# A change to a kernel

A Trainium2 kernel in raw Bass. Each change is traced through the code before it is run; then its result is given, and at the end why.

## The inputs

The reference program's inputs, by name, type and shape:

~~~text
x: float32 [4, 256, 128]
ctx_1024: float32 [4, 1601, 128]
L0_xattn_Wk: float32 [128, 128]
L0_xattn_Wv: float32 [128, 128]
L0_xattn_bv: float32 [128]
L0_xattn_Wq: float32 [128, 128]
L0_xattn_bq: float32 [128]
L0_xattn_Wo: float32 [128, 128]
L0_xattn_bo: float32 [128]
L0_ffn_router_w: float32 [128, 4]
L0_ffn_router_b: float32 [4]
L0_ffn_w1: float32 [4, 128, 512]
L0_ffn_w3: float32 [4, 128, 512]
L0_ffn_w2: float32 [4, 512, 128]
~~~

## The kernel

This version passes the check below. Parts that the changes do not touch are left out, as marked.

~~~python
import concourse.bass as bass
from concourse import mybir
from contextlib import ExitStack
F32 = mybir.dt.float32
F32R = mybir.dt.float32r
ALU = mybir.AluOpType
ACT = mybir.ActivationFunctionType
AXX = mybir.AxisListType.X
def xattn_moe_program(nc, x, ctx, ctxT, front, small, w1, w3, w2, out):
    B, S, D = x.shape
    KC = ctx.shape[1]
    E, _, F = w1.shape
    P = 128
    NJ = S // P
    NT = B * NJ
    FULL = KC // P
    TAIL = KC - FULL * P
    NCH = FULL + 1
# ... lines 19 to 24 stand in the diff
    TPH = HT // P
    BPH = B // HALVES
    FC = F // P
    UNITS = HALVES * E * FC
    LAST = UNITS - FC
    BANK = 512
# ... lines 31 to 33 left out
    CTX_SLOTS = B - 1
# ... lines 35 to 45 left out
    def group_chunks(g):
        return range(4 * g, min(4 * g + 4, NCH))
# ... lines 48 to 50 left out
    with stack:
        def sb(name, shape, dt=F32):
            return stack.enter_context(nc.sbuf_tensor(name, shape, dt))
        def ps(name, cols):
            return stack.enter_context(nc.psum_tensor(name, [P, cols], F32))
        def sem(name):
            return stack.enter_context(nc.semaphore(name))
        x_sb = sb("x_sb", [P, NT, D])
        x_bias = sb("x_bias", [P, NT, D])
# ... lines 60 to 62 left out
        ctx_sb = sb("ctx_sb", [P, CTX_SLOTS, NCH, D])
        ctxT_raw = sb("ctxT_raw", [P, KPAD])
        ctxT_hi = sb("ctxT_hi", [P, 2, KPAD], F32R)
        ctxT_lo = sb("ctxT_lo", [P, 2, KPAD], F32R)
# ... lines 67 to 75 stand in the diff
        pcT = sb("pcT", [P, S])
# ... lines 77 to 83 stand in the diff
        x0T = front_sb[:, 2 * D + 2:2 * D + 2 + P]
        wq_sum, sum_bias = front_sb[:, 2 * D:2 * D + 1], front_sb[:, 2 * D:2 * D + 2]
        wv_sb, woT, bo_sb = small_sb[:, 0:D], small_sb[:, D:2 * D], small_sb[0:1, 2 * D:3 * D]
        rw_sb, rb_sb = small_sb[:, 3 * D:3 * D + E], small_sb[:, 3 * D + E:3 * D + 2 * E]
        bv_sb = small_sb[:, 3 * D + 2 * E:3 * D + 2 * E + 1]
        qk_w = sb("qk_w", [P, D])
# ... lines 90 to 95 stand in the diff
        raw_max = sb("raw_max", [P, 1])
        half_power = sb("half_power", [P, 1])
# ... lines 98 to 110 left out
        euler = sb("euler", [P, TPH * E])
        below = sb("below", [P, E, E])
        logits = sb("logits", [P, NT, E])
        top = sb("top", [P, TPH])
        shifted = sb("shifted", [P, TPH, E])
        ex = sb("ex", [P, TPH, E])
        greater = sb("greater", [P, TPH, E, E])
        equal = sb("equal", [P, TPH, E, E])
        beaten = sb("beaten", [P, TPH, E, E])
        rank = sb("rank", [P, TPH, E])
        kept = sb("kept", [P, TPH, E])
# ... lines 122 to 132 stand in the diff
        act_a = probs[:, 0, 0:2 * HT].rearrange("p (n t) -> p n t", t=HT)
        gated = probs[:, 1, 0:2 * HT].rearrange("p (n t) -> p n t", t=HT)
        h_hi = probsT_hi[:, 0, :, :].rearrange("p c q -> p (c q)")[:, 0:3 * HT].rearrange("p (n t) -> p n t", t=HT)
        h_lo = probsT_lo[:, 0, :, :].rearrange("p c q -> p (c q)")[:, 0:3 * HT].rearrange("p (n t) -> p n t", t=HT)
# ... lines 137 to 146 stand in the diff
        def whole_columns(lo, hi):
            part = lo // SPLIT_A
# ... lines 149 to 152 left out
        acc = [side[:, 2 * BANK:3 * BANK], side[:, 3 * BANK:4 * BANK]]
# ... lines 154 to 156 left out
        batch1_xn1T_ps = scores[:, 2 * BANK:2 * BANK + S]
        a_ps = [scores[:, 0:HT], scores[:, 512:512 + HT]]
        b_ps = [scores[:, 1024:1024 + HT], scores[:, 1536:1536 + HT]]
# ... lines 160 to 171 left out
        ctx_loaded = [(sem(f"ctx_first{b}"), sem(f"ctx_rest{b}")) for b in range(B)]
        raw_loaded = [sem(f"raw_loaded{r}") for r in range(RAW)]
        gates_out = sem("gates_out")
        rows_loaded = [sem(f"rows_loaded{h}") for h in range(HALVES)]
# ... lines 176 to 181 left out
        dve_took = sem("dve_took")
# ... lines 183 to 186 left out
        pv_done = sem("pv_done")
# ... lines 188 to 193 left out
        shift_ready, ex_ready, gates_ready = sem("shift_ready"), sem("ex_ready"), sem("gates_ready")
        wh_ready, wl_ready, wl_late = sem("wh_ready"), sem("wl_ready"), sem("wl_late")
# ... lines 196 to 202 stand in the diff
        READERS = {"out_bias": "A", "vo_w": "A", "xn1T": "A", "q": "Q", "probsT_both": "D", "probsT": "A", "probsT_split": "AD",
                   "attn": "D", "xn2T": "AD", "logits": "D", "gates": "A", "x2T": "D", "last_y": "D"}
# ... lines 205 to 208 left out
            move = SHIFT if lo >= SPLIT_A else 0
            return side[:, lo + move:hi + move]
# ... lines 211 to 217 stand in the diff
            if b == 1:
                slots += [("vo_w",), ("out_bias",)]
            if b >= 2:
                slots += [("attn", b - 2)]
            if b >= 3:
                slots += [("logits", b - 3)]
            if b < B:
                tile = [probs_slot(2 * b, g) for g in range(NG)]
                if b == 1:
                    slots += tile + [("xn1T", b + 1), ("q", b + 1)]
                elif b + 1 < B:
# ... lines 229 to 233 left out
        late = {2: [("logits", 2), ("attn", 3)], 3: [("gates", 0)], 7: [("xn2T", 3)], 9: [("logits", 3)],
# ... lines 235 to 238 left out
        place = {s: n for n, s in enumerate(slots)}
        banks = []
        for n in range(len(slots)):
            usable = (0, 1, 2, 3) if n < place[("vo_w",)] else (0, 1, 3) if n < place[("xn2T", B - 2)] else (0, 1)
            banks.append(max(usable, key=lambda k: banks[::-1].index(k) if k in banks else len(slots) - k))
        def bank(s):
            return (transit + acc)[banks[place[s]]]
        def before(n):
            return max((m for m in range(n) if banks[m] == banks[n]), default=None)
        def takes(s, reader):
            return sum(reader in READERS[k[0]] for k in slots[:place[s] + 1])
        def lows(n):
            return sum((m in LOW_ON_DVE) == (n in LOW_ON_DVE) for m in range(n + 1))
        def takings(k, i=None):
            whole = k + k // E * (BPH - 1)
            return whole + 1 + ((BPH - 1 if k % E == E - 1 else 0) if i is None else i)
        BATCH_COLUMNS = [slice(i * S, (i + 1) * S) for i in range(BPH)]
        last_y = [acc[0][:, 0:S], bank(("last_y",))[:, 0:S]]
        def last_part(n, h):
            m = BPH * (n - LAST) + h
            return m // FC, m % FC
# ... lines 260 to 265 stand in the diff
            xv = x.rearrange("b (p j) d -> p b j d", j=NJ)
            xs = x_sb[:, :, :].rearrange("p (b j) d -> p b j d", j=NJ)
            def load_ctxT(b):
                if b >= 2:
                    sp.wait_ge(ctxT_split, 2 * (b - 1))
                sp.dma_start(ctxT_raw[:, 0:SPLIT_A], ctxT[b, :, 0:SPLIT_A]).then_inc(raw_first, 16)
                sp.dma_start(ctxT_raw[:, SPLIT_A:KPAD], ctxT[b, :, SPLIT_A:KPAD]).then_inc(raw_rest, 16)
            def load_ctx(b):
                if b >= CTX_SLOTS:
                    sp.wait_ge(pv_done, b - CTX_SLOTS + 1)
                keys = ctx[b, 0:FULL * P, :].rearrange("(p c) d -> p c d", c=FULL)
                sp.dma_start(ctx_sb[:, b % CTX_SLOTS, 0:8, :], keys[:, 0:8, :]).then_inc(ctx_loaded[b][0], 16)
                sp.dma_start(ctx_sb[:, b % CTX_SLOTS, 8:FULL, :], keys[:, 8:FULL, :]).then_inc(ctx_loaded[b][1], 16)
                sp.dma_start(ctx_sb[0:TAIL, b % CTX_SLOTS, FULL, :], ctx[b, FULL * P:KC, :]).then_inc(ctx_loaded[b][1], 16)
            sp.dma_start(xs[:, 0], xv[:, 0]).then_inc(x0_loaded, 16)
            sp.dma_start(front_sb[:, :], front).then_inc(front_loaded, 16)
            sp.dma_start(xs[:, 1], xv[:, 1]).then_inc(x1_loaded, 16)
            for i, (lo, hi) in enumerate(((0, BANK), (BANK, SPLIT_A), (SPLIT_A, KPAD))):
# ... lines 284 to 290 left out
            def load_piece(k):
# ... lines 292 to 294 left out
                elif k >= RAW:
                    sp.wait_ge(wl_ready, k - RAW + 1)
                src = (w1[e], w3[e], w2[e].rearrange("(c p) d -> p c d", p=P))[which]
                dst = w_raw[:, k % RAW, :]
                if which == 2:
                    dst = dst.rearrange("p (c d) -> p c d", d=D)
                sp.dma_start(dst, src).then_inc(raw_loaded[k % RAW], 16)
            def spread_gates(half):
                sp.wait_ge(act_took, takes(("gates", half), "A"))
                sp.dma_start(gates_dram[half].rearrange("e t p -> (e t) p"), gatesT[:, half, :]).then_inc(gates_out, 16)
                sp.wait_ge(gates_out, 16 * (half + 1))
                rows = gates_dram[half].rearrange("(o e) t p -> o (e t p)", o=1).broadcast_to([P, E * HT])
                sp.dma_start(gate_rows[:, half].rearrange("p e t -> p (e t)"), rows).then_inc(rows_loaded[half], 16)
# ... lines 308 to 318 left out
            for b in range(B):
                sp.wait_ge(y_ready, b + 1)
                sp.dma_start(out[b], y_sb[:, b * S:(b + 1) * S]).then_inc(stored, 16)
            sp.wait_ge(stored, 16 * B)
        @block.gpsimd
        def _(pool):
# ... lines 325 to 327 left out
            def normalise(ln, dst, tiles, rstd_sem, count, out_sem):
                pool.wait_ge(rstd_sem, count)
                for j in range(NJ):
                    nc.gpsimd.tensor_scalar(dst[:, j, :], tiles[:, j, :], mean_var[:, ln, j, 0:1],
                                            rstd[:, ln, j:j + 1], ALU.subtract, ALU.mult).then_inc(out_sem, 1)
# ... lines 333 to 341 left out
            def ln2(b):
                rstd_of(1, var2_ready, rstd2_ready, b + 1)
# ... lines 344 to 359 stand in the diff
                nc.gpsimd.tensor_copy(ctxT_hi[:, b % 2, lo:hi], ctxT_raw[:, lo:hi]).then_inc(ctxT_high, 1)
                ctxT_low(b, i)
            def ctxT_low(b, *parts):
                for i in parts:
                    lo, hi = ((0, SPLIT_A), (SPLIT_A, KPAD))[i]
                    pool.wait_ge(ctxT_high, 2 * (b - 1) + i + 1)
                    nc.gpsimd.tensor_tensor(ctxT_lo[:, b % 2, lo:hi], ctxT_raw[:, lo:hi], ctxT_hi[:, b % 2, lo:hi].bitcast(F32),
                                            ALU.subtract).then_inc(ctxT_split, 1)
            def weight_low(k):
                pool.wait_ge(wh_ready, k + 1)
                e, which = k // 3, k % 3
                nc.gpsimd.tensor_tensor(w_lo[:, e, which, :], w_raw[:, k % RAW, :],
                                        w_hi[:, e, which, :].bitcast(F32), ALU.subtract).then_inc(wl_ready, 1)
# ... lines 373 to 376 left out
            def router_halves():
# ... lines 378 to 381 left out
                pool.wait_ge(pool_step, 6)
# ... lines 383 to 389 stand in the diff
            def bias_x(b):
                if b == 0:
                    pool.wait_ge(act_took, takes(("out_bias",), "A"))
# ... lines 393 to 396 left out
                tiles = slice(NJ * b, NJ * (b + 1))
                nc.gpsimd.tensor_tensor(x_bias[:, tiles, :], x_sb[:, tiles, :],
# ... lines 399 to 413 left out
            nc.gpsimd.memset(ones_row[:, :], 1.0).then_inc(consts_ready, 1)
            nc.gpsimd.affine_select(out=below[:, :, :], in_=below[:, :, :], compare_op=ALU.is_ge, fill=1.0, base=0,
                                    pattern=[[-1, E], [1, E]], channel_multiplier=0).then_inc(consts_ready, 1)
# ... lines 417 to 423 stand in the diff
                    ln2(b - 2)
# ... lines 425 to 428 left out
                elif b + 1 < B:
                    ctxT_low(b + 1, 0, 1)
                for k in BESIDE[b]:
                    weight_low(k)
# ... lines 433 to 439 stand in the diff
                if n >= 3:
                    pool.wait_ge(y_done, n - 2)
                nc.gpsimd.tensor_tensor(h_lo[:, n % 3, :], h_f[n % 3], h_hi[:, n % 3, :].bitcast(F32),
                                        ALU.subtract).then_inc(hl_done, 1)
# ... lines 444 to 458 left out
        def _(act):
            def take(s):
                act.wait_ge(filled, place[s] + 1)
            def copy(dst, src, s):
                nc.scalar.activation(dst, src, ACT.Copy).then_inc(act_took, 1)
            def take_xn1T(b):
                s = ("xn1T", b)
                take(s)
                copy(xn1T[:, :], bank(s)[:, 0:S], s)
            def take_q(b):
                s = ("q", b)
                take(s)
                nc.scalar.activation(q_hi[:, b % 2, :], bank(s)[:, 0:S], ACT.Identity,
                                     bias=q_bias[:, 0:1]).then_inc(q_rounded, 1)
            def take_probsT(t, g):
                s = probs_slot(t, g)
# ... lines 475 to 482 stand in the diff
                    act.wait_ge(max_ready, t + 1)
                    if t >= 2:
                        act.wait_ge(filled, place[probs_slot(t - 2, groups_of(t - 2)[-1])] + 1)
# ... lines 486 to 489 left out
            def exp_pieces(t, first_done):
                act.wait_ge(max_ready, t + 1)
                for i, done in enumerate((first_done, exped)):
                    c = slice(i * BANK, (i + 1) * BANK)
                    columns = score_columns if t else first_columns
                    nc.scalar.activation(probs[:, t, c], columns(i * BANK, (i + 1) * BANK), ACT.Exp, bias=neg_max[:, t:t + 1],
                                         scale=1.0 if t else first_rstd[:, :],
                                         accum_out=exp_sum[:, t, 2 * i:2 * i + 1]).then_inc(done, 1)
# ... lines 498 to 501 left out
            def take_pc(b):
                act.wait_ge(pv_done, b + 1)
# ... lines 504 to 509 stand in the diff
                copy(xn2T_hi[:, b * S:(b + 1) * S], bank(s)[:, 0:S], s)
            def take_gates(half):
                s = ("gates", half)
                take(s)
                copy(gatesT[:, half, :], bank(s)[0:TPH * E, 0:P], s)
            def weight_high(k):
                e, which = k // 3, k % 3
                act.wait_ge(raw_loaded[k % RAW], 16 * (k // RAW + 1))
                nc.scalar.activation(w_hi[:, e, which, :], w_raw[:, k % RAW, :], ACT.Copy).then_inc(wh_ready, 1)
            nc.scalar.preload_act_table(ACT.Exp)
            act.wait_ge(qk_made, 1)
            nc.scalar.activation(qk_w[:, :], qk_ps, ACT.Copy, scale=SCALE).then_inc(qk_ready, 1)
            act.wait_ge(sum_bias_made, 1)
            nc.scalar.activation(sum_bias_row[:, :], sum_bias_ps, ACT.Copy, scale=SCALE).then_inc(sum_bias_ready, 1)
            act.wait_ge(row_made, 1)
            nc.scalar.activation(mean_std_row, mean_std_ps, ACT.Copy).then_inc(row_ready, 1)
            act.wait_ge(q_made, 1)
            nc.scalar.activation(q_whole[:, 0:P], q_ps[0], ACT.Copy).then_inc(q_first_ready, 1)
            act.wait_ge(q_bias_made, 1)
            nc.scalar.activation(q_bias[:, :], q_bias_ps, ACT.Copy, scale=SCALE).then_inc(q_bias_ready, 1)
            act.wait_ge(q_bias_ready, 1)
            act.wait_ge(q_made, 2)
            nc.scalar.activation(q_whole[:, P:S], q_ps[1], ACT.Identity, bias=q_bias[:, 0:1]).then_inc(q_rounded, 1)
            act.wait_ge(xn1T_batch1, 1)
            nc.scalar.activation(xn1T[:, :], batch1_xn1T_ps, ACT.Copy).then_inc(xn1T_batch1_ready, 1)
# ... lines 535 to 537 left out
            for g in range(SPLIT_G, NG):
                take_probsT(0, g)
            for b in range(1, B):
# ... lines 541 to 543 left out
                if b == 1:
                    take(("vo_w",))
# ... lines 546 to 551 stand in the diff
                        take_xn1T(b + 1)
                    if g == 1:
# ... lines 554 to 563 left out
                    take_xn2T(b - 2)
                exp_half(2 * b + 1, 0)
# ... lines 566 to 576 stand in the diff
                    act.wait_ge(h_done, n - 1)
                nc.scalar.activation(act_a[:, n % 2, :], a_ps[n % 2], ACT.Silu).then_inc(silu_done, 1)
            def high(n):
# ... lines 580 to 582 left out
                nc.scalar.activation(h_hi[:, n % 3, :], h_f[n % 3], ACT.Copy).then_inc(hh_done, 1)
# ... lines 584 to 587 left out
            high(0)
            high(1)
            take_pc(B - 1)
            take_xn2T(B - 2)
            for n in range(2, UNITS - 1):
# ... lines 593 to 595 left out
                high(n)
                if n == 24:
                    act.wait_ge(x_times_gate, 1)
                    act.wait_ge(scored, 2 * NT)
                    nc.scalar.activation(xg_hi, x_gated, ACT.Copy).then_inc(xg_high, 1)
# ... lines 601 to 611 left out
            for i, c in enumerate(BATCH_COLUMNS):
                act.wait_ge(h_done, UNITS + i)
                nc.scalar.activation(h_hi[:, n % 3, c], h_f[n % 3][:, c], ACT.Copy).then_inc(hh_done, 1)
        @block.vector
        def _(dve):
# ... lines 617 to 633 left out
            def normalise(ln, dst, tiles, sem_in, count, sem_out):
                dve.wait_ge(sem_in, count)
                for j in range(NJ):
                    nc.vector.tensor_scalar(dst[:, j, :], tiles[:, j, :], mean_var[:, ln, j, 0:1],
                                            rstd[:, ln, j:j + 1], ALU.subtract, ALU.mult).then_inc(sem_out, 1)
# ... lines 639 to 650 left out
            def normalise_second():
                dve.wait_ge(second_rstd, 1)
                nc.vector.tensor_scalar(xn1[:, 1, :], x_sb[:, 1, :], mean_rstd[:, 0:1], mean_rstd[:, 1:2],
                                        ALU.subtract, ALU.mult).then_inc(second_normed, 1)
# ... lines 655 to 661 left out
            def ctxT_round(b):
                dve.wait_ge(scored, 2 * NJ * (b - 1))
                for i, (lo, hi) in enumerate(((0, SPLIT_A), (SPLIT_A, KPAD))):
                    dve.wait_ge((raw_first, raw_rest)[i], 16 * b)
                    nc.vector.tensor_copy(ctxT_hi[:, b % 2, lo:hi], ctxT_raw[:, lo:hi]).then_inc(ctxT_high, 1)
# ... lines 667 to 696 left out
            def denominators(b):
                dve.wait_ge(exped, 4 * (b + 1))
                t = slice(NJ * b, NJ * (b + 1))
                then(nc.vector.tensor_reduce(denom[:, t], exp_sum[:, t, 0:3 if b == 0 else 2], AXX, ALU.add))
                then(nc.vector.reciprocal(rdenom[:, t], denom[:, t]))
            def probs_both(t, g):
                s = probs_slot(t, g)
                dve.wait_ge(filled, place[s] + 1)
                b, j = t // NJ, t % NJ
                at = (slice(None), b % 2, slice(4 * g, 4 * g + 4), slice(j * P, (j + 1) * P))
                src = bank(s)[:, 0:4 * P].rearrange("p (c q) -> p c q", q=P)
                then(nc.vector.tensor_copy(probsT_hi[at], src))
                nc.vector.tensor_tensor(probsT_lo[at], src, probsT_hi[at].bitcast(F32), ALU.subtract).then_inc(dve_took, 1)
            def probs_low(t, g):
# ... lines 711 to 719 stand in the diff
                                               q_hi[:, b % 2, :].bitcast(F32), ALU.add,
                                               ALU.subtract).then_inc(q_split, 1)
            def weight_low_late(k):
                e, which = k // 3, k % 3
                dve.wait_ge(wh_ready, k + 1)
                nc.vector.tensor_tensor(w_lo[:, e, which, :], w_raw[:, k % RAW, :],
                                        w_hi[:, e, which, :].bitcast(F32), ALU.subtract).then_inc(wl_late, 1)
            def add_attn(b):
                s = ("attn", b)
# ... lines 729 to 731 left out
                for j in range(NJ):
                    t = NJ * b + j
                    ins = nc.vector.scalar_tensor_tensor(x2[:, t, :], bank(s)[:, j * P:(j + 1) * P], rdenom[:, t:t + 1],
                                                         x_bias[:, t, :], ALU.mult, ALU.add)
                    if j == NJ - 1:
                        ins.then_inc(dve_took, 1)
                dve.wait_ge(dve_took, takes(s, "D"))
# ... lines 739 to 749 left out
            def xn2T_low(b):
                s = ("xn2T", b)
                dve.wait_ge(act_took, takes(s, "A"))
                c = slice(b * S, (b + 1) * S)
                nc.vector.tensor_tensor(xn2T_lo[:, c], bank(s)[:, 0:S], xn2T_hi[:, c].bitcast(F32),
                                        ALU.subtract).then_inc(dve_took, 1)
            def take_logits(b):
# ... lines 757 to 762 left out
                nc.vector.tensor_tensor(lg, lg, parts[:, :, 1, :], ALU.add).then_inc(dve_took, 1)
                dve.wait_ge(dve_took, takes(s, "D"))
            def half_logits(half):
                return logits[:, half * TPH:(half + 1) * TPH, :]
            def shift_logits(half):
                lg = half_logits(half)
                then(nc.vector.tensor_reduce(top[:, :], lg, AXX, ALU.max))
                nc.vector.tensor_tensor(shifted[:, :, :], lg,
                                        top[:, :].rearrange("p (t o) -> p t o", o=1).broadcast_to([P, TPH, E]),
                                        ALU.subtract).then_inc(shift_ready, 1)
            def compare_logits(half):
                lg = half_logits(half)
                as_j = lg.rearrange("p t (o j) -> p t o j", o=1).broadcast_to([P, TPH, E, E])
                as_e = lg.rearrange("p t (e o) -> p t e o", o=1).broadcast_to([P, TPH, E, E])
                nc.vector.tensor_tensor(greater[:, :, :, :], as_j, as_e, ALU.is_gt)
                then(nc.vector.tensor_tensor(equal[:, :, :, :], as_j, as_e, ALU.is_equal))
            def rank_experts(half):
                then(nc.vector.tensor_tensor(equal[:, :, :, :], equal[:, :, :, :],
                                             below[:, :, :].rearrange("p (o e) j -> p o e j", o=1)
                                             .broadcast_to([P, TPH, E, E]), ALU.mult))
                then(nc.vector.tensor_tensor(beaten[:, :, :, :], greater[:, :, :, :], equal[:, :, :, :], ALU.add))
                then(nc.vector.tensor_reduce(rank[:, :, :], beaten[:, :, :, :], AXX, ALU.add))
            def make_gates(half):
# ... lines 786 to 789 left out
                nc.vector.tensor_tensor(gates[:, :, :].rearrange("p e t -> p t e"), kept[:, :, :],
                                        rkept[:, :].rearrange("p (t o) -> p t o", o=1).broadcast_to([P, TPH, E]),
# ... lines 792 to 804 left out
            probs_both(0, 0)
            probs_both(0, 1)
# ... lines 807 to 813 stand in the diff
                if b >= 2:
                    maxima(2 * b)
                if b == 2:
                    ctxT_round(b + 1)
                if b >= 2:
# ... lines 819 to 825 stand in the diff
                    xn2T_low(b - 2)
# ... lines 827 to 832 left out
            def combine(k):
# ... lines 834 to 837 left out
                dst = moeT[:, :] if e == 0 else gated[:, k % 2, :]
                if e < E - 1:
                    nc.vector.tensor_tensor(dst, acc[(k + 1) % 2][:, 0:HT], gate_rows[:, half, e, :], ALU.mult).then_inc(y_taken, 1)
                    if e:
                        dve.wait_ge(y_taken, takings(k, 0))
                        then(nc.vector.tensor_tensor(moeT[:, :], moeT[:, :], dst, ALU.add))
                    return
                for i, c in enumerate(BATCH_COLUMNS):
                    nc.vector.tensor_tensor(dst[:, c], acc[(k + 1) % 2][:, c], gate_rows[:, half, e, c],
                                            ALU.mult).then_inc(y_taken, 1)
                for i, c in enumerate(BATCH_COLUMNS):
                    dve.wait_ge(y_taken, takings(k, i))
                    nc.vector.tensor_tensor(moeT[:, c], moeT[:, c], dst[:, c], ALU.add).then_inc(moe_ready, 1)
            def gate_x():
                dve.wait_ge(x_added, 1)
                dve.wait_ge(rows_loaded[HALVES - 1], 16)
                dve.wait_ge(pv_done, B)
                nc.vector.tensor_tensor(x_gated, x_whole, gate_rows[:, HALVES - 1, E - 1, :], ALU.mult).then_inc(x_times_gate, 1)
            def gated_low():
                dve.wait_ge(xg_high, 1)
                nc.vector.tensor_tensor(xg_lo, x_gated, xg_hi.bitcast(F32), ALU.subtract).then_inc(xg_split, 1)
            def add_last(i):
                c = BATCH_COLUMNS[i]
                b = BPH * (HALVES - 1) + i
                dve.wait_ge(y_done, UNITS - FC + FC // BPH * (i + 1))
                nc.vector.tensor_tensor(y_sb[:, b * S:(b + 1) * S], moeT[:, c], last_y[i], ALU.add).then_inc(y_ready, 1)
            def add_x2(b):
# ... lines 865 to 867 left out
                nc.vector.tensor_tensor(moeT[:, c], moeT[:, c], bank(s)[:, 0:S], ALU.add).then_inc(dve_took, 1)
                dve.wait_ge(dve_took, takes(s, "D"))
            def finish(b):
# ... lines 871 to 874 left out
                nc.vector.tensor_tensor(y_sb[:, b * S:(b + 1) * S], moeT[:, c], bank(s)[:, 0:S], ALU.add).then_inc(dve_took, 1)
                dve.wait_ge(dve_took, takes(s, "D"))
# ... lines 877 to 883 left out
            def low(n):
                dve.wait_ge(hh_done, n + 1)
# ... lines 886 to 892 stand in the diff
            residual(B - 2)
# ... lines 894 to 899 left out
            for n in range(2, UNITS - 1):
# ... lines 901 to 929 left out
                if n == UNITS - 3:
                    combine(HALVES * E - 2)
# ... lines 932 to 948 left out
            for i, c in enumerate(BATCH_COLUMNS):
                dve.wait_ge(hh_done, UNITS + i)
                nc.vector.tensor_tensor(h_lo[:, n % 3, c], h_f[n % 3][:, c], h_hi[:, n % 3, c].bitcast(F32),
                                        ALU.subtract).then_inc(hl_dve, 1)
# ... lines 953 to 955 left out
        def _(pe):
# ... lines 957 to 966 left out
            def emptied(old):
                if old[0] == "q":
                    pe.wait_ge(q_split, old[1])
                elif READERS[old[0]].endswith("D"):
                    pe.wait_ge(dve_took, takes(old, "D"))
                else:
                    pe.wait_ge(act_took, takes(old, "A"))
            def last_in(i):
                return slots[max(n for n in range(len(slots)) if banks[n] == i)]
            def matmul3(dst, lhs_hi, lhs_lo, rhs_hi, rhs_lo, first=True, last=True):
                nc.tensor.matmul(dst, lhs_hi, rhs_hi, start=first, stop=False)
                nc.tensor.matmul(dst, lhs_hi, rhs_lo, start=False, stop=False)
                return nc.tensor.matmul(dst, lhs_lo, rhs_hi, start=False, stop=last)
# ... lines 980 to 986 left out
            def fill_q(b):
                s = ("q", b)
                open_slot(s)
                pe.wait_ge(act_took, takes(("xn1T", b), "A"))
                nc.tensor.matmul(bank(s)[:, 0:S], qk_w[:, :], xn1T[:, :], start=True, stop=True).then_inc(filled, 1)
# ... lines 992 to 1015 left out
            def second_score(i):
# ... lines 1017 to 1026 left out
                elif i == 2:
# ... lines 1028 to 1030 left out
            def score(t, h):
# ... lines 1032 to 1036 left out
                q = slice(j * P, (j + 1) * P)
# ... lines 1038 to 1051 left out
                if j == 0 and h == 0:
                    pe.wait_ge(q_split, b)
# ... lines 1054 to 1060 stand in the diff
                    if b >= 1:
                        pe.wait_ge(pc_copied, b)
                    else:
                        emptied(last_in(2))
# ... lines 1065 to 1082 stand in the diff
            def fill_attn(b):
                s = ("attn", b)
                open_slot(s)
                pe.wait_ge(pc_copied, b + 1)
                pe.wait_ge(act_took, takes(("vo_w",), "A"))
                for j in range(NJ):
                    ins = nc.tensor.matmul(bank(s)[:, j * P:(j + 1) * P], pcT[:, j * P:(j + 1) * P], vo_w[:, :],
                                           start=True, stop=True)
                ins.then_inc(filled, 1)
            def fill_xn2T(b):
# ... lines 1093 to 1095 left out
                for j in range(NJ):
                    ins = nc.tensor.transpose(bank(s)[:, j * P:(j + 1) * P], xn2[:, j, :], ident[:, :])
                ins.then_inc(filled, 1)
            def fill_logits(b):
                s = ("logits", b)
                open_slot(s)
                pe.wait_ge(dve_took, takes(("xn2T", b), "D"))
                pe.wait_ge(router_ready, 1)
                for j in range(NJ):
                    q = slice(b * S + j * P, b * S + (j + 1) * P)
                    dst = bank(s)[:, 2 * E * j:2 * E * (j + 1)]
                    nc.tensor.matmul(dst, xn2T_hi[:, q], rw_pair[:, :], start=True, stop=False)
                    ins = nc.tensor.matmul(dst, xn2T_lo[:, q], rw_high[:, :], start=False, stop=True)
                ins.then_inc(filled, 1)
            def fill_gates(half):
# ... lines 1111 to 1113 left out
                nc.tensor.transpose(bank(s)[0:TPH * E, 0:P], gates[:, :, :].rearrange("p e t -> p (e t)"),
                                    ident[:, :]).then_inc(filled, 1)
            def fill_x2T(b):
                s = ("x2T", b)
                open_slot(s)
                pe.wait_ge(dve_took, takes(("attn", b), "D"))
                for j in range(NJ):
                    ins = nc.tensor.transpose(bank(s)[:, j * P:(j + 1) * P], x2[:, NJ * b + j, :], ident[:, :])
# ... lines 1122 to 1147 left out
            def batch1_q():
                open_slot(("q", 1))
                pe.wait_ge(xn1T_batch1_ready, 1)
                nc.tensor.matmul(bank(("q", 1))[:, 0:S], qk_w[:, :], xn1T[:, :], start=True, stop=True).then_inc(filled, 1)
# ... lines 1152 to 1179 left out
            def expert_a(n):
# ... lines 1181 to 1185 left out
                if n % (E * FC) == 0:
                    pe.wait_ge(dve_took, takes(("xn2T", BPH * (half + 1) - 1), "D"))
# ... lines 1188 to 1213 left out
            def expert_out(n):
# ... lines 1215 to 1226 left out
                matmul3(acc[(k + 1) % 2][:, 0:HT], w_hi[:, e, 2, d], w_lo[:, e, 2, d], h_hi[:, n % 3, :], h_lo[:, n % 3, :],
                        first=(c == 0), last=(c == FC - 1)).then_inc(y_done, 1)
            def last_expert_out(n):
# ... lines 1230 to 1232 left out
                last = n == UNITS - 1
                for h, cols in enumerate(BATCH_COLUMNS):
                    i, c = last_part(n, h)
                    d = slice(c * D, (c + 1) * D)
                    w2_hi, w2_lo = w_hi[:, E - 1, 2, d], w_lo[:, E - 1, 2, d]
                    dst, h_high = last_y[i], h_hi[:, n % 3, cols]
                    pe.wait_ge(hh_done, n + 1 + (h if last else 0))
                    nc.tensor.matmul(dst, w2_lo, h_high, start=(c == 0), stop=False)
                    nc.tensor.matmul(dst, w2_hi, h_high, start=False, stop=False)
                    pe.wait_ge(hl_dve if n in LOW_ON_DVE else hl_done, lows(n) + (h if last else 0))
                    ins = nc.tensor.matmul(dst, w2_hi, h_lo[:, n % 3, cols], start=False, stop=(c == FC - 1))
                ins.then_inc(y_done, 1)
            def value_run(b, *cuts):
                if b >= 0:
                    values(b, *cuts)
# ... lines 1248 to 1259 left out
            for b in range(1, B):
# ... lines 1261 to 1268 left out
                    score(2 * b, 0)
                fill_probsT(2 * b - 1, order[2])
# ... lines 1271 to 1285 stand in the diff
                fill_probsT(2 * b, 0)
                fill_probsT(2 * b, 1)
# ... lines 1288 to 1299 left out
                value_run(v, 6, 8)
                if b == 1:
                    fill_q(b + 1)
                value_run(v, 8, 12)
                if nxt and b >= 2:
                    fill_xn2T(b - 2)
                value_run(v, 12, 13)
# ... lines 1307 to 1316 left out
            values(B - 1, 0, NCH)
# ... lines 1318 to 1332 left out
def kernel(**inputs):
# ... lines 1334 to 1337 left out
    P = 128
    x, ctx = inputs["x"], inputs["ctx_1024"]
    B, S, D = x.shape
    KC = ctx.shape[1]
    FULL = KC // P
    E = inputs["L0_ffn_w1"].shape[0]
# ... lines 1344 to 1367 left out
~~~

## The check

Each version is built for the chip and then run in the instruction-level simulator with its race detector on. The run must end, and the outputs must be finite and agree with the reference within bounds. A version can fail by a data race, a semaphore race, a deadlock, NaN or inf, wrong values, a read of memory that it has not written, or a refusal by the build. The simulator fills memory that was never written with NaN and refuses most reads of bytes that still belong to an earlier tile.

## Change 1, to the kernel above

~~~diff
--- before.py
+++ after.py
@@ -19,6 +19,8 @@
     KPAD = ctxT.shape[2]
     SPLIT_G = 2
     SPLIT_C = 4 * SPLIT_G
+    MORE_G = SPLIT_G + 1
+    MORE_C = 4 * MORE_G
     NG = -(-NCH // 4)
     HALVES = 2
     HT = NT // HALVES * P
@@ -67,9 +69,11 @@
         probs = sb("probs", [P, 2, KPAD])
         probsT_hi = sb("probsT_hi", [P, 2, SPLIT_C, S], F32R)
         probsT_lo = sb("probsT_lo", [P, 2, SPLIT_C, S], F32R)
-        probsT = sb("probsT", [P, 2, NCH - SPLIT_C, S])
-        ctx_hi = sb("ctx_hi", [P, SPLIT_C, D], F32R)
-        ctx_lo = sb("ctx_lo", [P, SPLIT_C, D], F32R)
+        probsT = sb("probsT", [P, NCH - MORE_C, S])
+        probsT_third_hi = sb("probsT_third_hi", [P, MORE_C - SPLIT_C, S], F32R)
+        probsT_third_lo = sb("probsT_third_lo", [P, MORE_C - SPLIT_C, S], F32R)
+        ctx_hi = sb("ctx_hi", [P, MORE_C, D], F32R)
+        ctx_lo = sb("ctx_lo", [P, MORE_C, D], F32R)
         xn1T = sb("xn1T", [P, S])
         q_hi = sb("q_hi", [P, 2, S], F32R)
         q_lo = sb("q_lo", [P, 2, S], F32R)
@@ -77,7 +81,6 @@
         xn2T_hi = sb("xn2T_hi", [P, NT * P], F32R)
         xn2T_lo = sb("xn2T_lo", [P, NT * P], F32R)
         ident = sb("ident", [P, P])
-        ones_row = sb("ones_row", [1, P])
         front_sb = sb("front_sb", [P, 2 * D + 2 + P])
         small_sb = sb("small_sb", [P, 3 * D + 2 * E + 1])
         wq_sb, wk_sb, bq_sb = front_sb[:, 0:D], front_sb[:, D:2 * D], front_sb[:, 2 * D + 1:2 * D + 2]
@@ -90,6 +93,7 @@
         vo_w = sb("vo_w", [P, D])
         q_bias = sb("q_bias", [P, 1])
         sum_bias_row, mean_std_row = vo_w[0:2, :], pcT[0:2, 0:P]
+        ones_row = pcT[0:1, P:2 * P]
         mean_std = sb("mean_std", [P, 2])
         mean_rstd = sb("mean_rstd", [P, 2])
         first_rstd = sb("first_rstd", [P, 1])
@@ -122,11 +126,11 @@
         kept_sum = sb("kept_sum", [P, TPH])
         rkept = sb("rkept", [P, TPH])
         gates = sb("gates", [P, E, TPH])
-        gatesT = sb("gatesT", [TPH * E, HALVES, P])
         RAW = 4
         w_raw = sb("w_raw", [P, RAW, F])
         w_hi = sb("w_hi", [P, E, 3, F], F32R)
         w_lo = sb("w_lo", [P, E, 3, F], F32R)
+        gatesT = front_sb[0:TPH * E, 0:HALVES * P].rearrange("t (h p) -> t h p", p=P)
         gate_rows = ctx_sb[:, :, :, :].rearrange("p b c d -> p (b c d)")[:, 0:HALVES * E * HT] \
             .rearrange("p (h e t) -> p h e t", h=HALVES, e=E)
         gates_dram = nc.dram_tensor("gates_scratch", (HALVES, E, TPH, P), F32, kind="Internal").ap()
@@ -137,10 +141,11 @@
         past_gates = HALVES * E * HT
         h_f = [ctx_sb[:, :, :, :].rearrange("p b c d -> p (b c d)")[:, past_gates:past_gates + HT],
                probs[:, 0, 2 * HT:3 * HT], probs[:, 1, 2 * HT:3 * HT]]
-        whole_chunks = probsT[:, 1, :, :].rearrange("p c q -> p (c q)")
-        x_whole, x_gated = whole_chunks[:, 0:HT], whole_chunks[:, HT:2 * HT]
+        x_bias_flat = x_bias[:, :, :].rearrange("p n d -> p (n d)")
+        x_whole, x_gated = ctxT_raw[:, 0:HT], ctxT_raw[:, HT:2 * HT]
+        first_third = x_bias_flat.rearrange("p (c q) -> p c q", q=S)
         xg_hi, xg_lo = ctxT_hi[:, 0, 0:HT], ctxT_hi[:, 0, HT:2 * HT]
-        moeT = probsT[:, 0, :, :].rearrange("p c q -> p (c q)")[:, 0:HT]
+        moeT = x_bias_flat[:, 0:HT]
         y_sb = x_sb[:, :, :].rearrange("p n d -> p (n d)")
         ctxT_whole = [t[:, :, :].rearrange("p n d -> p (n d)") for t in (x2, x_bias)]
         q_whole = xn2[:, :, :].rearrange("p n d -> p (n d)")
@@ -196,7 +201,8 @@
         a_done, b_done, y_done = sem("a_done"), sem("b_done"), sem("y_done")
         silu_done, h_done, hh_done, hl_done = sem("silu_done"), sem("h_done"), sem("hh_done"), sem("hl_done")
         hl_dve = sem("hl_dve")
-        ctx_high, ctx_low, pv_half = sem("ctx_high"), sem("ctx_low"), sem("pv_half")
+        ctx_first_high, ctx_high, ctx_low = sem("ctx_first_high"), sem("ctx_high"), sem("ctx_low")
+        pv_third, pv_half = sem("pv_third"), sem("pv_half")
         x_added, x_times_gate, xg_high, xg_split = sem("x_added"), sem("x_times_gate"), sem("xg_high"), sem("xg_split")
         y_taken, moe_ready, y_ready = sem("y_taken"), sem("moe_ready"), sem("y_ready")
         dve_step = sem("dve_step")
@@ -211,7 +217,8 @@
         def groups_of(t):
             return [*range(SPLIT_G, NG), *range(SPLIT_G)] if t == 1 else range(NG)
         def probs_slot(t, g):
-            return ("probsT_both" if t == 0 and g < SPLIT_G else "probsT_split" if g < SPLIT_G else "probsT", t, g)
+            split = g < (MORE_G if t >= NJ else SPLIT_G)
+            return ("probsT_both" if t == 0 and split else "probsT_split" if split else "probsT", t, g)
         slots = [("q", 1)] + [probs_slot(0, g) for g in range(NG)]
         for b in range(1, B + 1):
             slots += [probs_slot(2 * b - 1, g) for g in groups_of(2 * b - 1)]
@@ -260,6 +267,9 @@
         def unit(n):
             half, e, c = n // (E * FC), n // FC % E, n % FC
             return half, e, c
+        CONTEXT_PARTS = [SPLIT_G, *range(SPLIT_G)]
+        def context_count(b, n):
+            return (b - 1) * MORE_G + n + 1
         block = stack.enter_context(nc.Block())
         @block.sync
         def _(sp):
@@ -344,16 +354,21 @@
                 if b >= 1:
                     pool.wait_ge(filled, place[("xn2T", b - 1)] + 1)
                 normalise(1, xn2, x2[:, NJ * b:NJ * (b + 1), :], rstd2_ready, b + 1, xn2_ready)
-            def context_halves(b):
-                pool.wait_ge(ctx_loaded[b][0], 16)
+            def context_halves():
+                pool.wait_ge(ctx_loaded[0][0], 16)
                 for i in range(2):
                     c = slice(i * SPLIT_C // 2, (i + 1) * SPLIT_C // 2)
-                    if b >= 1:
-                        pool.wait_ge((pv_half, pv_done)[i], b)
-                    nc.gpsimd.tensor_copy(ctx_hi[:, c, :], ctx_sb[:, b % CTX_SLOTS, c, :]).then_inc(ctx_high, 1)
-                    pool.wait_ge(ctx_high, 2 * b + i + 1)
-                    nc.gpsimd.tensor_tensor(ctx_lo[:, c, :], ctx_sb[:, b % CTX_SLOTS, c, :], ctx_hi[:, c, :].bitcast(F32),
-                                            ALU.subtract).then_inc(ctx_low, 1)
+                    nc.gpsimd.tensor_copy(ctx_hi[:, c, :], ctx_sb[:, 0, c, :]).then_inc(ctx_first_high, 1)
+                    pool.wait_ge(ctx_first_high, i + 1)
+                    context_low(0, i, ctx_low)
+            def context_low(b, i, done):
+                c = slice(4 * i, 4 * i + 4)
+                nc.gpsimd.tensor_tensor(ctx_lo[:, c, :], ctx_sb[:, b % CTX_SLOTS, c, :], ctx_hi[:, c, :].bitcast(F32),
+                                        ALU.subtract).then_inc(done, 1)
+            def context_lows(b):
+                for n, i in enumerate(CONTEXT_PARTS):
+                    pool.wait_ge(ctx_high, context_count(b, n))
+                    context_low(b, i, ctx_low)
             def ctxT_halves(b, i):
                 lo, hi = ((0, SPLIT_A), (SPLIT_A, KPAD))[i]
                 pool.wait_ge((raw_first, raw_rest)[i], 16 * b)
@@ -383,7 +398,7 @@
                 nc.gpsimd.tensor_tensor(rw_pair[:, E:2 * E], rw_sb, rw_pair[:, 0:E].bitcast(F32), ALU.subtract).then_inc(router_ready, 1)
             def whole_x():
                 pool.wait_ge(dve_took, takes(("xn2T", B - 1), "D"))
-                pool.wait_ge(pv_done, B)
+                pool.wait_ge(dve_took, takes(("attn", B - 1), "D"))
                 half = slice((HALVES - 1) * HT, HALVES * HT)
                 nc.gpsimd.tensor_tensor(x_whole, xn2T_hi[:, half].bitcast(F32), xn2T_lo[:, half].bitcast(F32),
                                         ALU.add).then_inc(x_added, 1)
@@ -417,7 +432,7 @@
             nc.gpsimd.memset(euler[:, :], 2.718281828459045).then_inc(pool_step, 1)
             ctxT_halves(1, 0)
             ctxT_halves(1, 1)
-            context_halves(0)
+            context_halves()
             router_halves()
             for b in range(1, B):
                 if b >= 2:
@@ -433,7 +448,7 @@
                 bias_x(b - 1)
                 if b + 2 < B:
                     ln1(b + 2)
-                context_halves(b)
+                context_lows(b)
             bias_x(B - 1)
             def low(n):
                 pool.wait_ge(hh_done, n + 1)
@@ -475,8 +490,16 @@
                 take(s)
                 b, j = t // NJ, t % NJ
                 n, rows = len(group_chunks(g)), chunk_rows(4 * g)
-                dst, c = (probsT_hi, 4 * g) if g < SPLIT_G else (probsT, 4 * g - SPLIT_C)
-                copy(dst[0:rows, b % 2, c:c + n, j * P:(j + 1) * P],
+                q = slice(j * P, (j + 1) * P)
+                if g < SPLIT_G:
+                    dst = probsT_hi[:, b % 2, 4 * g:4 * g + n, q]
+                elif s[0] == "probsT_split":
+                    dst = probsT_third_hi[:, :, q]
+                elif g == SPLIT_G:
+                    dst = first_third[:, :, q]
+                else:
+                    dst = probsT[0:rows, :, q]
+                copy(dst,
                      bank(s)[0:rows, 0:n * P].rearrange("p (c q) -> p c q", q=P), s)
             def exp_half(t, h):
                 if h == 0:
@@ -504,6 +527,16 @@
                 if b >= 1:
                     act.wait_ge(filled, place[("attn", b - 1)] + 1)
                 nc.scalar.activation(pcT[:, :], acc[0][:, 0:S], ACT.Copy).then_inc(pc_copied, 1)
+            def context_high(b, i):
+                act.wait_ge(ctx_loaded[b][1 if i == SPLIT_G else 0], 32 if i == SPLIT_G else 16)
+                if i == SPLIT_G and b >= 2:
+                    act.wait_ge(pv_third, b - 1)
+                if i == 0:
+                    act.wait_ge(pv_half, b)
+                if i == 1:
+                    act.wait_ge(pv_done, b)
+                c = slice(4 * i, 4 * i + 4)
+                nc.scalar.activation(ctx_hi[:, c, :], ctx_sb[:, b % CTX_SLOTS, c, :], ACT.Copy).then_inc(ctx_high, 1)
             def take_xn2T(b):
                 s = ("xn2T", b)
                 take(s)
@@ -546,6 +579,7 @@
                     copy(vo_w[:, :], bank(("vo_w",))[:, 0:D], ("vo_w",))
                     take(("out_bias",))
                     copy(out_bias[:, :], bank(("out_bias",))[:, 0:D], ("out_bias",))
+                context_high(b, SPLIT_G)
                 for g in range(NG):
                     take_probsT(2 * b, g)
                     if g == 1 and b == 2:
@@ -566,11 +600,13 @@
                 if b == 1:
                     take_q(b + 1)
                 exp_half(2 * b + 1, 1)
+                context_high(b, 0)
                 if b + 1 == B:
                     weight_high(BESIDE[b][2])
                 if b + 1 < B and b >= 2:
                     take_xn2T(b - 2)
                 take_pc(b - 1)
+                context_high(b, 1)
             def silu(n):
                 act.wait_ge(a_done, n + 1)
                 if n >= 2:
@@ -711,9 +747,14 @@
                 s = probs_slot(t, g)
                 dve.wait_ge(act_took, takes(s, "A"))
                 b, j = t // NJ, t % NJ
-                at = (slice(None), b % 2, slice(4 * g, 4 * g + 4), slice(j * P, (j + 1) * P))
-                nc.vector.tensor_tensor(probsT_lo[at], bank(s)[:, 0:4 * P].rearrange("p (c q) -> p c q", q=P),
-                                        probsT_hi[at].bitcast(F32), ALU.subtract).then_inc(dve_took, 1)
+                q = slice(j * P, (j + 1) * P)
+                if g < SPLIT_G:
+                    at = (slice(None), b % 2, slice(4 * g, 4 * g + 4), q)
+                    high, lower = probsT_hi[at].bitcast(F32), probsT_lo[at]
+                else:
+                    high, lower = probsT_third_hi[:, :, q].bitcast(F32), probsT_third_lo[:, :, q]
+                nc.vector.tensor_tensor(lower, bank(s)[:, 0:4 * P].rearrange("p (c q) -> p c q", q=P), high,
+                                        ALU.subtract).then_inc(dve_took, 1)
             def q_low(b):
                 dve.wait_ge(q_rounded, b + 1)
                 nc.vector.scalar_tensor_tensor(q_lo[:, b % 2, :], bank(("q", b))[:, 0:S], q_bias[:, 0:1],
@@ -807,7 +848,7 @@
             for b in range(1, B):
                 if b == 1:
                     maxima(2 * b)
-                for g in range(SPLIT_G):
+                for g in range(SPLIT_G if b == 1 else MORE_G):
                     probs_low(2 * b - 1, g)
                 if b == 1:
                     ln1_stats(2)
@@ -819,7 +860,7 @@
                     residual(b - 2)
                 if b >= 3:
                     take_logits(b - 3)
-                for g in range(SPLIT_G):
+                for g in range(MORE_G):
                     probs_low(2 * b, g)
                 maxima(2 * b + 1)
                 if b == B - 1:
@@ -886,7 +927,7 @@
                 dve.wait_ge(y_done, n - 2)
                 nc.vector.tensor_tensor(h_lo[:, n % 3, :], h_f[n % 3], h_hi[:, n % 3, :].bitcast(F32),
                                         ALU.subtract).then_inc(hl_dve, 1)
-            for g in range(SPLIT_G):
+            for g in range(MORE_G):
                 probs_low(NT - 1, g)
             product(0)
             product(1)
@@ -1054,7 +1095,7 @@
                 for c0, c1 in pieces:
                     ins = nc.tensor.matmul(score_columns(c0, c1), low, ctxT_hi[:, b % 2, c0:c1], start=False, stop=True)
                 ins.then_inc(scored, 1)
-            VALUE_ORDER = [*range(SPLIT_C, NCH), *range(SPLIT_C)]
+            VALUE_ORDER = [*range(MORE_C, NCH), *range(SPLIT_C, MORE_C), *range(SPLIT_C)]
             def values(b, first, end):
                 if first == 0:
                     pe.wait_ge(act_took, takes(probs_slot(NJ * b + 1, NG - 1), "A"))
@@ -1065,18 +1106,22 @@
                     pe.wait_ge(ctx_loaded[b][1], 32)
                 for n in range(first, end):
                     c = VALUE_ORDER[n]
-                    if c == 0:
-                        pe.wait_ge(dve_took, takes(probs_slot(NJ * b + 1, SPLIT_G - 1), "D"))
-                    if c in (0, SPLIT_C // 2):
-                        pe.wait_ge(ctx_low, 2 * b + (2 if c else 1))
-                    if c < SPLIT_C:
-                        ins = matmul3(acc[0][:, 0:S], ctx_hi[:, c, :], ctx_lo[:, c, :], probsT_hi[:, b % 2, c, :],
-                                      probsT_lo[:, b % 2, c, :], first=(n == 0), last=(n == NCH - 1))
+                    split = c < (MORE_C if b else SPLIT_C)
+                    if c in (0, SPLIT_C // 2, SPLIT_C) and split:
+                        pe.wait_ge(dve_took, takes(probs_slot(NJ * b + 1, SPLIT_G if c == SPLIT_C else SPLIT_G - 1), "D"))
+                        pe.wait_ge(ctx_low, SPLIT_G + context_count(b, CONTEXT_PARTS.index(c // 4)) if b else c // 4 + 1)
+                    if split:
+                        p_hi, p_lo = (probsT_hi[:, b % 2, c, :], probsT_lo[:, b % 2, c, :]) if c < SPLIT_C else \
+                            (probsT_third_hi[:, c - SPLIT_C, :], probsT_third_lo[:, c - SPLIT_C, :])
+                        ins = matmul3(acc[0][:, 0:S], ctx_hi[:, c, :], ctx_lo[:, c, :], p_hi, p_lo, first=(n == 0), last=(n == NCH - 1))
                         if c == SPLIT_C // 2 - 1 and b + 1 < B:
                             ins.then_inc(pv_half, 1)
+                        if c == MORE_C - 1 and b + 1 < B:
+                            ins.then_inc(pv_third, 1)
                     else:
                         r = chunk_rows(c)
-                        ins = nc.tensor.matmul(acc[0][:, 0:S], ctx_sb[0:r, b % CTX_SLOTS, c, :], probsT[0:r, b % 2, c - SPLIT_C, :],
+                        whole = first_third[:, c - SPLIT_C, :] if c < MORE_C else probsT[0:r, c - MORE_C, :]
+                        ins = nc.tensor.matmul(acc[0][:, 0:S], ctx_sb[0:r, b % CTX_SLOTS, c, :], whole,
                                                start=(n == 0), stop=(n == NCH - 1))
                 if end == NCH:
                     ins.then_inc(pv_done, 1)
@@ -1271,15 +1316,16 @@
                 fill_probsT(2 * b - 1, order[3])
                 if b >= 2:
                     score(2 * b, 1)
-                value_run(v, 0, 4)
                 if b == 1:
+                    value_run(v, 0, 5)
                     pe.wait_ge(small_loaded, 16)
                     fill_product(("vo_w",), (wv_sb, woT))
                     pe.wait_ge(consts_ready, CONSTS)
                     fill_product(("out_bias",), (bv_sb.broadcast_to([P, P]), woT), (ones_row[:, :], bo_sb))
                 if b >= 2:
+                    value_run(v, 0, 1)
                     fill_attn(b - 2)
-                value_run(v, 4, 5)
+                    value_run(v, 1, 5)
                 if b >= 3:
                     fill_logits(b - 3)
                 value_run(v, 5, 6)
~~~

### Trace

1. Hunks in order.
 - MORE_G=3, MORE_C=12 are added.
 - `probsT` shrinks to `[P, NCH-12, S]`; `probsT_third_hi/lo` are new; `ctx_hi/lo` grow to 12 chunks.
 - `ones_row` moves into `pcT[0:1, P:2P]`, and `gatesT` into `front_sb`.
 - `x_whole`/`x_gated` move to `ctxT_raw`; `first_third` and `moeT` move to `x_bias`.
 - Semaphores `ctx_first_high` and `pv_third` are new.
 - `probs_slot` makes group 2 split for t>=2.
 - Pool's `context_halves(b)` becomes `context_lows(b)`; ACT gains `context_high`.
 - `whole_x` swaps one wait.
 - `take_probsT`, `probs_low` and the DVE loop bounds change.
 - `values` gets a new order and new waits, and the `value_run` cuts move.

2. Shapes. `value_run(v, 12, 13)` gives NCH=13, so FULL=12. `late` names batch 3, so B=4, NT=8, S=256, HT=512. `probsT` is [P,1,256]. `x_bias` holds 8*128=1024 columns, so `first_third` is [P,4,256], chunks 8..11. The third pair is [P,4,256]. `take_probsT` writes 4 chunks for group 2 and one chunk with `rows` for group 3; both shapes match. `context_high` is a ScalarE Copy into F32R, the form of `weight_high`; nothing new puts GpSimd on PSUM.

3. Space. `probsT` gives back 9216 bytes per partition, the third pair takes 8192, `ctx_hi/lo` take 4096 more, and `ones_row` and `gatesT` return 512+1024. Net growth is 1536 bytes. The total cannot be formed from the printed lines.

4. Value order: n=0 is chunk 12, n=1..4 are 8..11, n=5..12 are 0..7. Does the one A wait at first==0 cover batch 0's group 2? `groups_of(1)` is [2,3,0,1]; the wait is on (1,3), after (1,2) in slot order, and t=0 is earlier still. Covered. Chunks 0 and 4 wait on D for (1,1). For b>=1, chunk 8 waits D on (2b+1, 2), and that D follows the A copy.

5. D counts. `takes` counts slots whose reader includes D, now also (t>=2, 2). DVE runs `range(SPLIT_G if b == 1 else MORE_G)` for t=1,3,5, MORE_G for t=2,4,6, and MORE_G for NT-1=7. t=0 uses `probs_both` for two groups. Each split slot has one increment. Could an xn2T slot lie between tile[1] and tile[2], so that D increments come out of order? ACT inserts only `take_xn1T(b+1)` at g==1, which is reader A, and PE's printed `fill_xn2T(b-2)`, under `if nxt and b >= 2`, follows `value_run(v, 8, 12)`. Lines 229 to 233 are left out, but the printed order agrees.

6. `ctx_high`: ACT issues parts 2,0,1 for each b, equal to CONTEXT_PARTS. `context_count(1,n)` = 1,2,3 and (3,n) = 7,8,9. `ctx_low` starts with 2 from batch 0, so PE waits 2+1 for chunk 8 of batch 1, 2+2 for chunk 0 and 2+3 for chunk 4. For b=0 the waits are 1 and 2. All match.

7. Overwriting `ctx_hi`. Part 2 of b=2 waits pv_third>=1, incremented at chunk 11 of batch 1 (batch 0 is not split there); b=3 waits 2. Part 0 waits pv_half>=b, at chunk 3 of batch b-1. Part 1 waits pv_done>=b, at chunk 7, the last. Pool's `ctx_lo` write follows `ctx_high`, hence the same PE reads. `matmul3`'s last matmul carries the increment, and the Trainium skill's tensor engine page has matmuls complete in program order.

8. Deadlock at ACT's `context_high(2, SPLIT_G)`, which waits chunk 11 of batch 1? PE reaches it after score(4,1), `value_run(v,0,1)` and `fill_attn(0)`. It needs probs of t=3 taken, pc_copied 1 from iteration 1, and ctx_low 3. Pool produced that at the end of iteration 1, after ACT's `context_high(1,·)`. DVE's `probs_low(3,2)` precedes everything later. Lines 541 to 543 should hold the t=3 takes but are left out; no cycle shows in print.

9. End of the loop, b=3: Pool's `weight_low(k)` for BESIDE[3] waits on `weight_high(BESIDE[b][2])`, which now follows `context_high(3,0)`, needing chunk 3 of batch 2. That chunk needs ctx_low from Pool's iteration 2, and Pool's `ln2(b - 2)` of iteration 3, for which PE also waits, stands before its `weight_low(k)`. There is no loop. ACT also waits on load_ctx(3), whose SP place relative to weight loads is left out; its own wait, pv_done>=1, is early.

10. Single-buffered `probsT` and third. ACT's copy for (2b,2) and (2b,3) waits `filled`. PE issues `fill_probsT(2b,0)` after `value_run(v,5,6)`, and `filled` climbs in slot order, so the reads of chunks 12 and 8..11 of batch b-1 are over. DVE's `third_lo` write follows act_took. For b=1 `value_run(v,0,5)` plays the same part.

11. `first_third` in `x_bias` against `bias_x(0)`, which writes columns 0..255, chunk 8. `bias_x(0)` waits ACT's take of out_bias; PE fills out_bias after `value_run(v, 0, 5)`, which includes chunks 8..11. The moved cut puts all four of these chunks ahead of out_bias. Later batches' biases follow on Pool.

12. `x_bias` is also `ctxT_whole[1]`, batch 0's raw columns, read by the first scores. ACT's `take_probsT(0,2)` overwrites it once filled. Is PE's `second_score` over these columns before that fill? Lines 1248 to 1259 and 1017 to 1030 are left out; the printed `groups_of(1)`, which takes groups 2 and 3 first, suggests the high columns are scored early. This stays open, with no conflict visible.

13. `moeT` at `x_bias` columns 0..511, tiles of batches 0 and 1. Those tiles are read by DVE's `add_attn(0)` and `add_attn(1)`, each ending in a dve_took wait, long before `combine(0)` on the same engine. Batches 2 and 3 use the other half.

14. `x_whole` in `ctxT_raw`. The last readers are Pool's `ctxT_low(3)` (same engine, with `ctxT_split`) and DVE's `ctxT_round(3)`, in iteration 2, before the dve_took for attn 3 and xn2T 3. The removed pv_done wait guarded `probsT`, no longer used here. `gate_x` keeps its own `pv_done, B`.

15. `ones_row` in `pcT`: columns 128..255 of row 0, while `mean_std_row` is columns 0..127. `take_pc(0)` overwrites it after pv_done>=1, later on PE than the out_bias product. The product waits CONSTS. `gatesT` covers wq/wk, read by the qk and bias products whose results ACT waited on at the start.

16. gate_rows over ctx_sb slot 0: batch 3's Pool and ACT readers precede PE's ctx_low waits in `values(3)`, which precede the gates fill. That order holds.

17. No printed line breaks. The riskiest new access is `first_third` in `x_bias`: its far end is closed by `value_run(v, 0, 5)` ahead of out_bias, its near end rests on lines left out. The forecast is a pass, with a data race there as the main alternative.

Verdict before the run: it passes the check (chance of passing: 73 in 100).

### Result

The version passed the check. It also gave the right result on a Trainium2 chip.

## Why change 1 passed

A near version failed with a semaphore race:

~~~text
SemaphoreRace: Activation (I-383) increments semaphore 187:ctx_high from 2 to 3 and is not ordered after Pool (I-151)'s wait for it >= 1, which can be met by Pool (I-149) (incremented it to 1) and also by this update: on hardware the wait may pass after either.
~~~

From that version to this one:

~~~diff
--- before.py
+++ after.py
@@ -202,5 +202,5 @@
         silu_done, h_done, hh_done, hl_done = sem("silu_done"), sem("h_done"), sem("hh_done"), sem("hl_done")
         hl_dve = sem("hl_dve")
-        ctx_high, ctx_low = sem("ctx_high"), sem("ctx_low")
+        ctx_first_high, ctx_high, ctx_low = sem("ctx_first_high"), sem("ctx_high"), sem("ctx_low")
         pv_third, pv_half = sem("pv_third"), sem("pv_half")
         x_added, x_times_gate, xg_high, xg_split = sem("x_added"), sem("x_times_gate"), sem("xg_high"), sem("xg_split")
@@ -270,5 +270,5 @@
         CONTEXT_PARTS = [SPLIT_G, *range(SPLIT_G)]
         def context_count(b, n):
-            return SPLIT_G + (b - 1) * MORE_G + n + 1
+            return (b - 1) * MORE_G + n + 1
         block = stack.enter_context(nc.Block())
         @block.sync
@@ -359,6 +359,6 @@
                 for i in range(2):
                     c = slice(i * SPLIT_C // 2, (i + 1) * SPLIT_C // 2)
-                    nc.gpsimd.tensor_copy(ctx_hi[:, c, :], ctx_sb[:, 0, c, :]).then_inc(ctx_high, 1)
-                    pool.wait_ge(ctx_high, i + 1)
+                    nc.gpsimd.tensor_copy(ctx_hi[:, c, :], ctx_sb[:, 0, c, :]).then_inc(ctx_first_high, 1)
+                    pool.wait_ge(ctx_first_high, i + 1)
                     context_low(0, i, ctx_low)
             def context_low(b, i, done):
@@ -1110,5 +1110,5 @@
                     if c in (0, SPLIT_C // 2, SPLIT_C) and split:
                         pe.wait_ge(dve_took, takes(probs_slot(NJ * b + 1, SPLIT_G if c == SPLIT_C else SPLIT_G - 1), "D"))
-                        pe.wait_ge(ctx_low, context_count(b, CONTEXT_PARTS.index(c // 4)) if b else c // 4 + 1)
+                        pe.wait_ge(ctx_low, SPLIT_G + context_count(b, CONTEXT_PARTS.index(c // 4)) if b else c // 4 + 1)
                     if split:
                         p_hi, p_lo = (probsT_hi[:, b % 2, c, :], probsT_lo[:, b % 2, c, :]) if c < SPLIT_C else \
~~~

The riskiest point is the hand-over of the `ctx_hi` conversion. Batch 0's halves are still rounded by Pool, while later batches are rounded by ACT in `context_high`. Nothing at b=1 orders ACT's first rounding after Pool's batch 0 work: `context_high(1, SPLIT_G)` waits only on `ctx_loaded`, because the `pv_third` wait starts at b=2. The batch 0 chunks issued before it on PE are 12 and 8 to 11, which are unsplit and need no `ctx_low`.

In the near version both engines incremented `ctx_high`. The message names the outcome: Activation (I-383) takes it from 2 to 3, unordered after Pool (I-151)'s wait >= 1, which Pool (I-149) was meant to meet. That wait could then pass before Pool's own copy had finished, and `context_low(0, i, ctx_low)` would read `ctx_hi` too early. The rule behind the message: an increment that could meet a wait in place of one that the wait counted must be ordered after that wait, or after the increments that the wait counted.

The passing version counts Pool's two copies on `ctx_first_high` and waits with `pool.wait_ge(ctx_first_high, i + 1)`. Only ACT increments `ctx_high`, so `context_count` drops its SPLIT_G. PE adds it back for `ctx_low`, where Pool's two batch 0 increments remain. The version also gave the right result on a chip; no chip run of the near version is shown.

The trace in hindsight. Step 6 is the step that bears on this point: counts 1, 2, 3 for batch 1, 7, 8, 9 for batch 3, and `ctx_low` offset by 2 all recount correctly. It never asked which engines increment `ctx_high`, nor why batch 0 has `ctx_first_high`, so the risk shown by the near run was passed over rather than closed. Step 5 overreaches in saying that ACT inserts only `take_xn1T(b+1)` at g==1: a second `if g == 1:` follows it, and its body is left out. Step 16 names only slot 0 for `gate_rows`; its extent depends on E. Steps 5, 8, 9 and 12 rested partly on left-out lines. The passing run settles for the checker the doubt of step 12 about `second_score` and `first_third`, and finds no cycle of the kind sought in steps 8 and 9.

To carry over. When part of a producer's work moves to another engine, list every engine that increments its semaphore. If an increment from the new engine could also meet a wait meant for the old one, and is ordered neither after that wait nor after the increments that this wait counted, either add such an order or give the two separate semaphores and rebase the counts.
